# A change to a kernel

A Trainium2 kernel in raw Bass. Each change is traced through the code before it is run; then its result is given, and at the end why.

## The inputs

The reference program's inputs, by name, type and shape:

~~~text
L0_attn_hidden_states: float32 [4, 512, 256]
L0_attn_Wq: float32 [256, 256]
L0_attn_bq: float32 [256]
L0_attn_Wk: float32 [256, 64]
L0_attn_bk: float32 [64]
L0_attn_Wv: float32 [256, 64]
L0_attn_bv: float32 [64]
L0_attn_Wo: float32 [256, 256]
L0_attn_bo: float32 [256]
L0_ffn_ln_w: float32 [256]
L0_ffn_ff_ln_w: float32 [256]
L0_ffn_wq: float32 [256, 2048]
L0_ffn_wk: float32 [256, 512]
L0_ffn_wv: float32 [256, 512]
L0_ffn_wo: float32 [2048, 256]
L0_ffn_wg: float32 [256, 16]
L0_ffn_w1: float32 [16, 256, 256]
L0_ffn_w3: float32 [16, 256, 256]
L0_ffn_w2: float32 [16, 256, 256]
L1_attn_q_kernel: float32 [256, 2048]
L1_attn_k_kernel: float32 [256, 512]
L1_attn_v_kernel: float32 [256, 512]
L1_attn_out_kernel: float32 [2048, 256]
L1_ffn_in_gamma: float32 [256]
L1_ffn_in_beta: float32 [256]
L1_ffn_agg_w: float32 [256, 256]
L1_ffn_agg_b: float32 [256]
L1_ffn_pn_gamma: float32 [256]
L1_ffn_pn_beta: float32 [256]
L1_ffn_d1_w: float32 [256, 1024]
L1_ffn_d1_b: float32 [1024]
L1_ffn_d2_w: float32 [1024, 256]
L1_ffn_d2_b: float32 [256]
L1_ffn_bc_w: float32 [256, 256]
L1_ffn_bc_b: float32 [256]
L1_ffn_gate_w: float32 [256, 256]
L1_ffn_gate_b: float32 [256]
L1_ffn_out_gamma: float32 [256]
L1_ffn_out_beta: float32 [256]
~~~

## The kernel

This version passes the check below. Parts that the changes do not touch are left out, as marked.

~~~python
import itertools
import numpy as np
import concourse.bass as bass
from concourse import mybir
from contextlib import ExitStack
P = 128
B, S, D = 4, 512, 256
T = S // P
NT = B * T
KC = D // P
E, TOPK, H = 16, 4, 256
HC = H // P
KV = 4
NEG = -1e30
LN_EPS, RMS_EPS, FFN_EPS = 1e-5, 1e-5, 1e-6
BANK = 512
NU = 4
QW = 512
KW = 128
WQKV = QW + 2 * KW
SH, SKV, SD = 32, 8, 8
KD = SKV * SD
PARTS = 3
# ... lines 24 to 27 left out
GATES, TOKEN = D, D + E
CAP = B * S
SPARE = E * CAP
BLOCKS = B * S * TOPK // P + E - 1
LATER = BLOCKS - E
EW = 3 * KC * H
# ... lines 34 to 37 left out
I32, U32 = mybir.dt.int32, mybir.dt.uint32
ALU, ACT, AX = mybir.AluOpType, mybir.ActivationFunctionType, mybir.AxisListType
class Count:
    def __init__(self, sem):
        self.sem, self.n = sem, 0
    def up(self, by=1):
        self.n += by
        return (self, self.n)
# ... lines 46 to 50 left out
    def wait_ge(self, *values):
        flat, most = list(values), {}
        while flat:
            v = flat.pop()
            if isinstance(v, list):
                flat.extend(v)
            elif v is not None and v[1] > max(self.met.get(v[0], 0), most.get(v[0], 0)):
                most[v[0]] = v[1]
        for count, value in most.items():
            self.eng.wait_ge(count.sem, value)
            self.met[count] = value
class Own:
    def __init__(self, made):
        self.made, self.n = made, 0
    def turn(self):
# ... lines 66 to 71 left out
        self.before, self.full, self.free = (bank.empty, bank.uses - 1), (bank.filled, bank.uses), (bank.empty, bank.uses)
# ... lines 73 to 78 left out
    def take(self):
        self.n += 1
        return Use(self.banks[(self.n - 1) % len(self.banks)])
class Slot:
    def __init__(self, ap, after):
        self.ap, self.after, self.users = ap, after, []
class Ring:
    def __init__(self, aps):
        self.slots, self.n = [Slot(a, []) for a in aps], 0
    def take(self):
        i = self.n % len(self.slots)
        self.slots[i] = Slot(self.slots[i].ap, self.slots[i].users)
        self.n += 1
        return self.slots[i]
class Step:
    def __init__(self, kind, of=None):
        self.kind, self.of = kind, of
# ... lines 96 to 103 left out
class Plan:
    def __init__(self, nc, io, out, ctx):
        self.nc, self.io, self.out, self.ctx = nc, io, out, ctx
        self.order = []
        self.scalar_made, self.vector_made, self.pool_made = (self.count(n) for n in ("scalar_made", "vector_made", "pool_made"))
        banks = [ctx.enter_context(nc.psum_tensor(f"bank{i}", [P, BANK], F32)) for i in range(8)]
        self.banks = [Bank(b[:, :], self.count(f"bank{i}_filled"), self.count(f"bank{i}_empty")) for i, b in enumerate(banks)]
        top = self.allocator(ctx, "g")
        self.res = top("res", [P, NT, D])
        self.ident = top("ident", [P, P])
        self.identb = top("identb", [P, P], BF16)
        self.half = top("minus_half", [P, NT])
# ... lines 116 to 124 stand in the diff
        self.wg = top("wg", [P, KC, E])
        self.sorted_read = self.summed_read = None
        self.parts_saved = nc.dram_tensor("parts_saved", (2, PARTS, D + KD, S), BF16, kind="Internal").ap()
        self.saved = [None] * B
        self.res_ready = [None] * NT
        self.values_weighed = self.count("values_weighed")
    def count(self, name):
        return Count(self.ctx.enter_context(self.nc.semaphore(name)))
# ... lines 133 to 136 left out
    def step(self, kind, of=None):
        s = Step(kind, of)
        self.order.append(s)
        return s
# ... lines 141 to 143 left out
        s.made = [self.pool_made.up() for _ in range(3)]
# ... lines 145 to 153 left out
        s.b, s.count = b, self.count(f"res_loaded{b}")
# ... lines 155 to 157 left out
        s.after = [(b.empty, b.uses) for b in self.banks]
# ... lines 159 to 161 left out
    def fetch(self, pieces):
        s = self.step("fetch")
        i = self.stage.n % 2
        slot = self.stage.take()
        s.pieces = [(view(slot.ap[rows, :]), src) for rows, view, src in pieces]
        s.count, s.after = self.stage_loaded[i], slot.after
        slot.loaded = s.count.up(16 * len(pieces))
        return slot
    def split(self, slot, width, hi, lo, after=None):
        s = self.step("split")
        s.raw, s.hi, s.lo, s.loaded, s.after = slot.ap[:, 0:width], hi, lo, slot.loaded, after
# ... lines 173 to 180 left out
        n.read = []
# ... lines 182 to 184 left out
        s.norm, s.tiles, s.eps, s.ready, s.after = norm, tiles, eps, ready, norm.read
        s.summed = [self.vector_made.up() for _ in tiles]
        s.aggregated = [self.vector_made.up() for _ in tiles]
        s.padded, s.rooted = self.vector_made.up(), self.pool_made.up()
        norm.read = [s.padded]
        return s.rooted
    def feature_major(self, srcs, ready, ring, hi, lo, scale=None, scale_ready=None, after=None):
        made, turned = [], []
# ... lines 193 to 203 left out
    def attention(self, ph, wide, roomy, ahead):
# ... lines 205 to 207 left out
        A = Phase()
        A.wide = wide
        A.hd = hd = 128 if wide else 64
        A.nk = nk = KW // hd
# ... lines 212 to 214 left out
        A.scale = 1.0 / float(np.sqrt(hd))
# ... lines 216 to 219 left out
        def fetch_o(c):
            rows = KV * hd
# ... lines 222 to 229 left out
        A.n_all = sb("n_tiles", [P, 4 * D])
# ... lines 231 to 233 left out
        A.w_hi, A.w_lo = (sb(f"w_{s}", [P, 2, KC * WQKV], F32R) for s in ("hi", "lo"))
        A.o_hi, A.o_lo = (sb(f"o_{s}", [P, 2, KV * D], F32R) for s in ("hi", "lo"))
        A.cs, A.sn = sb("cos", [P, T, hd]), sb("sin", [P, T, hd])
        A.lnw = sb("lnw", [P, KC])
        A.mask = sb("mask", [P, 2 * P], BF16)
# ... lines 239 to 241 left out
        s.after, s.count = fence, self.count(f"p{ph}_const")
        s.cos, s.sin = (io["rope1_cos"], io["rope1_sin"]) if wide else (io["rope0_cos"], io["rope0_sin"])
        s.norm_w = None if wide else io["L0_ffn_ln_w"]
        A.const = s.count.up(32 if wide else 48)
        s.zeroed, s.right, A.masked = (self.pool_made.up() for _ in range(3))
# ... lines 247 to 256 left out
        A.aT_hi, A.aT_lo = (sb(f"aT_{s}", [P, B, KC, S], F32R) for s in ("hi", "lo"))
# ... lines 258 to 266 left out
        small = Ring([sb(f"small{i}", [P, 3, KV])[:, :, :] for i in range(3)])
        norm = self.norm_buffers(sb, "ln")
        A.r2 = sb("rms", [P, T])
        n_tile = Ring([A.n_all[:, i * D:(i + 1) * D] for i in range(4)])
        n_s = 2 if wide else 3
        sring, tring, wring = (Banks(self.banks[i:j]) for i, j in ((0, n_s), (n_s, n_s + 2), (n_s + 2, 8)))
        aT_ready, r2_read = {}, [None]
        def norm_batch(b):
            tiles = [b * T + t for t in range(T)]
            ready = [self.res_ready[i] for i in tiles]
            rooted = self.statistics(norm, [self.res[:, i, :] for i in tiles], LN_EPS, ready)
# ... lines 278 to 296 left out
            made, turned = yield from self.feature_major([x.ap for x in s.slots], s.made, tring, A.aT_hi[:, b], A.aT_lo[:, b],
# ... lines 298 to 385 left out
        def turn(o, kt):
# ... lines 387 to 407 left out
        def project_out(wd):
            o = wd.os[0]
            s = self.step("project_out", A)
            s.o, s.hi, s.lo, s.use = o, wd.hi, wd.lo, wring.take()
            s.ready = [wd.use.free, o_ready[o.c]]
            wd.hi.users.append(s.use.full)
            wd.lo.users.append(s.use.full)
            o_used[o.c] = s.use.full
            s.i = o.b * T + o.t
            s.res_ready = self.res_ready[s.i]
            self.res_ready[s.i] = s.use.free
# ... lines 419 to 425 stand in the diff
                try:
                    return next(routing[0])
                except StopIteration:
                    routing.pop(0)
        routing, done = [], []
        units = [(c, b) for c in range(NU) for b in range(B)]
        normed = {b: norm_batch(b) for b in range(B)}
        made = Phase()
        for n_piece, _ in enumerate(prepare(0, 0, made)):
# ... lines 435 to 438 left out
        for n_u, (c, b) in enumerate(units):
# ... lines 440 to 451 left out
            pieces = 8 * T // (KV * len(steps))
            def beside():
# ... lines 454 to 459 stand in the diff
            if not wide and (c, b) == (NU - 1, 0):
                self.routed = self.router(ph, A.rows, A.n_all, [x.users for x in n_tile.slots] + [self.sorted_clear], self.sorted_clear)
# ... lines 462 to 512 left out
        self.routing = itertools.chain(*routing)
# ... lines 514 to 516 left out
        s.zeroed, A.blanked = self.pool_made.up(), self.vector_made.up()
        s.after = self.tables_made
        A.blank_count = self.count(f"p{ph}_blanked")
    def clear(self, A, e):
        s = self.step("clear", A)
        s.e, s.after = e, self.sorted_read
        self.sorted_clear = A.blank_count.up(16)
    def router(self, ph, rows, b, w_free, sorted_clear):
        R = Phase()
        R.rows = Ring(rows)
        R.hT = Ring([b[:, 0:2 * D]])
        R.lnw, at = b[:, 2 * D:3 * D], 3 * D
        def small(n):
# ... lines 530 to 532 left out
        R.ms, R.rs = small(2), small(2)
        R.ext = small(2 * (E + 4)).rearrange("p (t e) -> p t e", t=2)
        R.rep = small(2 * (E + 4)).rearrange("p (t e) -> p t e", t=2)
        R.top8 = small(16).rearrange("p (t e) -> p t e", t=2)
        R.ex, R.sel, R.pos = (small(2 * E).rearrange("p (t e) -> p t e", t=2) for _ in range(3))
        R.selb = small(E).bitcast(BF16).rearrange("p (t e) -> p t e", t=2)
        R.gs = small(4).rearrange("p (a t) -> p a t", a=2)
        R.place = Ring([small(8).bitcast(U32).rearrange("p (t k) -> p t k", t=2) for _ in range(2)])
        R.most = small(16).rearrange("p (t e) -> p t e", t=2)
        s = self.step("router", R)
        s.count, s.after, s.tables = self.count(f"p{ph}_lnw"), w_free, self.tables_made
        R.lnw_loaded = s.count.up(16)
        R.sentinels = [self.vector_made.up() for _ in range(4)][-1]
        s.padded = [self.vector_made.up() for _ in rows]
        R.started = self.vector_made.up()
        R.clear = sorted_clear
        R.saved = [self.count(f"p{ph}_summed{i}") for i in range(2)]
        R.sent = [self.count(f"p{ph}_sent{i}") for i in range(len(rows))]
        R.free = w_free
        R.n, R.read, R.all_saved, R.all_sent = 0, Phase(), [], []
        R.read.norm = R.read.small = None
        R.counted = R.started
        return R
    def route(self, R, tiles, ring, wait):
# ... lines 557 to 611 stand in the diff
        stack = ExitStack()
        sb = self.allocator(stack, f"p{ph}", ("left", "right")[ph % 2])
        yield
        A = Phase()
        R = self.routed
        fence = self.fence()
        A.w = sb("w", [P, E, EW])
        A.jump = sb("jump", [P, TOPK * TOPK - 1])
        A.upto = sb("upto", [P, E, E])
        A.day = sb("day", [P, 2])
        A.start = sb("start", [P, 2, E])
        A.iota = sb("iota", [P, 2 + 2 * E + TOPK * TOPK - 1], I32)
        h_in = Ring([sb(f"h_in{i}", [P, ROW])[:, :] for i in range(6)])
        hT = Ring([sb(f"hT{i}", [P, D])[:, :] for i in range(2)])
# ... lines 626 to 629 left out
        A.gate = sb("gate", [P, LATER])
        A.pick = sb("pick", [P, E])
        A.over = sb("over", [P, E, TOPK * TOPK - 1])
        A.cnt, A.ov, A.end, A.beg, A.lo, A.inn, A.w1 = (sb(n, [P, E]) for n in ("cnt", "ov", "end", "beg", "lo", "inn", "w1"))
        A.cum = sb("cum", [P, E, E])
        A.three, A.sums, A.list = sb("three", [P, 3, E]), sb("sums", [P, 3]), sb("list", [P, 2])
        A.li = sb("li", [1, 2 * P], I32)
        A.which = sb("which", [P, LATER + 1, E], BF16)
        A.one = sb("one", [P, LATER + 1, E])
        A.xin = sb("xin", [P, NT, D])
        upring, turnring, yring = Banks(self.banks[0:2]), Banks(self.banks[2:6]), Banks(self.banks[6:8])
# ... lines 641 to 647 stand in the diff
        s.iotas = [self.pool_made.up() for _ in range(5)]
        A.tables = [self.vector_made.up() for _ in range(3)]
        def weights(e):
# ... lines 651 to 654 left out
        pieces = self.routing
        for _ in pieces:
            pass
        self.boundary = list(self.boundary) + R.all_sent
# ... lines 659 to 685 left out
        def aturn_block(i):
# ... lines 687 to 689 left out
            o.act.users.append(o.at.full)
        def down_block(i):
            o = block[i]
            s = self.step("block_down", A)
            s.o, o.down, o.y = o, yring.take(), y.take()
# ... lines 695 to 706 stand in the diff
            s.steps = [self.vector_made.up() for _ in range(15)]
            return s.steps
        def spread_list(counted):
            s = self.step("list_spread", A)
            s.counted, s.turned, s.uses = counted, turnring.take(), [turnring.take() for _ in range(2)]
            s.whiched = self.vector_made.up()
            A.rows_listed = A.offsets_listed = s.turned.free
            A.gates_listed = s.uses[1].free
        counted = count_blocks()
# ... lines 716 to 718 left out
        turn_block(1)
        for i in range(BLOCKS):
            if i == 4:
# ... lines 722 to 731 stand in the diff
            if i:
                aturn_block(i - 1)
            up_block(i, 1)
# ... lines 735 to 738 left out
            if i + 2 < BLOCKS:
                turn_block(i + 2)
        aturn_block(BLOCKS - 1)
# ... lines 742 to 750 stand in the diff
    def small_attention(self, ph, ahead):
        io = self.io
        stack = ExitStack()
        sb = self.allocator(stack, f"p{ph}", ("left", "right")[ph % 2])
        A = Phase()
        PRE = "L0_attn_"
        WW = D + 2 * KD + D
        A.w_hi, A.w_lo = (sb(f"w_{s}", [P, KC, WW], F32R) for s in ("hi", "lo"))
        A.bq, A.bk = sb("bq", [P, D // P]), sb("bk", [KD, 1])
        A.bv, A.bo = sb("bv", [P, KD]), sb("bo", [P, D])
        def put(c0, n):
            return lambda a: a[:, 0:KC * WW].rearrange("p (c n) -> p c n", c=KC)[:, :, c0:c0 + n]
        slot = self.fetch([(slice(0, P), put(0, D), chunks(io[PRE + "Wq"])),
# ... lines 764 to 767 left out
        s.after, s.count = self.boundary, self.count(f"p{ph}_const")
# ... lines 769 to 773 left out
        A.q_st = [sb("q_st0", [P, SH, S], BF16)]
        A.k_st = [sb(f"k_st{i}", [P, SKV, S], BF16) for i in range(2)]
        A.fill = sb("fill", [PARTS, 2, S], BF16)
# ... lines 777 to 780 left out
        s.count, s.v_aug = self.count(f"p{ph}_ones"), [x.ap for x in v_aug.slots]
        zeroed, filled, A.ones = [s.zeroed[-1]], s.filled[-1], s.count.up(32)
        s.v_zeroed, s.v_made = [], []
        for _ in range(2):
            s.v_zeroed.append(self.pool_made.up())
            s.v_made.append(self.pool_made.up())
        A.v_filled = s.v_made[-1]
        uT_hi, uT_lo = (Ring([sb(f"uT_{s}{i}", [P, KC, S], F32R)[:, :, :] for i in range(1)]) for s in ("hi", "lo"))
        q32 = Ring([sb(f"q32_{i}", [P, S])[:, :] for i in range(2)])
        A.r32 = sb("r32", [P, S])
# ... lines 791 to 793 left out
        A.nmax = sb("nmax", [P, 2, T, 8])
        A.nm_p = [sb(f"nm_p{i}", [8, PARTS, S], BF16) for i in range(2)]
        A.nm_r = sb("nm_r", [8, S])
# ... lines 797 to 801 left out
        norm = self.norm_buffers(sb, "ln")
        n_tile = Ring([sb(f"n_tile{i}", [P, D])[:, :] for i in range(4)])
        sring, tring = Banks(self.banks[0:3]), Banks(self.banks[3:5])
        oring, wring = Banks(self.banks[5:6]), Banks(self.banks[6:8])
# ... lines 806 to 809 left out
        def prelude(b):
            tiles = [b * T + t for t in range(T)]
            ready = [self.res_ready[i] for i in tiles]
            rooted = self.statistics(norm, [self.res[:, i, :] for i in tiles], LN_EPS, ready)
            yield
            slots, made = [], []
# ... lines 816 to 825 left out
            u_ready, turned = yield from self.feature_major([x.ap for x in slots], made, wring, uh.ap, ul.ap,
# ... lines 827 to 829 left out
            saved = []
# ... lines 831 to 945 left out
        def tail(b):
            oh, ol = oT_hi.take(), oT_lo.take()
            otm = o_tm_of[b]
            o_ready, turned = yield from self.feature_major([otm.ap[:, t, :] for t in range(T)], [o_made[b]] * T, wring,
# ... lines 950 to 960 left out
        for _ in prelude(0):
# ... lines 962 to 965 left out
        for _ in range(LEAD):
# ... lines 967 to 989 left out
        for _ in tail(B - 1):
            pass
        stack.close()
    def thought(self, ph, final, roomy, ahead):
# ... lines 994 to 996 left out
        A = Phase()
        PRE = "L1_ffn_"
        slot = self.fetch([(slice(0, P), lambda a: a[:, 0:KC * D].rearrange("p (c n) -> p c n", c=KC),
# ... lines 1000 to 1003 left out
        A.gw_hi, A.gw_lo = (sb(f"gw_{s}", [P, KC * D], F32R) for s in ("hi", "lo"))
        A.agg, A.bc = sb("agg", [P, KC, D]), sb("bc", [P, KC, D])
        A.d1, A.d2 = sb("d1", [P, KC, HH]), sb("d2", [P, HN, D])
        A.d1b = sb("d1b", [P, HN])
        A.gb, A.og, A.ob = sb("gb", [P, D]), sb("og", [P, D]), sb("ob", [P, D])
# ... lines 1009 to 1012 left out
        first, const = s.first.up(64), s.count.up(16 * 11)
# ... lines 1014 to 1027 left out
        norm_last, norm, nrm4 = (self.norm_buffers(sb, "ll", tiles=B), self.norm_buffers(sb, "ln", tiles=T - 1),
                                 self.norm_buffers(sb, "l4", parts=B, tiles=1))
        norm_out = [self.norm_buffers(sb, f"lo{i}") for i in range(2)]
        wring, cring = Banks(self.banks[0:6]), Banks(self.banks[6:8])
        u_ready, g_ready = {}, {}
        def layer_norm(stats, tiles):
            ready = [self.res_ready[i] for i in tiles]
            rooted = self.statistics(stats, [self.res[:, i, :] for i in tiles], LN_EPS, ready)
# ... lines 1036 to 1073 left out
        def ln4(dst, src, ready, gamma, beta, loaded):
            rooted = self.statistics(nrm4, [src], FFN_EPS, [ready])
# ... lines 1076 to 1081 left out
        read = {"tT": None, "hid": None, "hid2": None}
# ... lines 1083 to 1124 left out
        gated = [self.scalar_made.up() for _ in range(NT)]
# ... lines 1126 to 1186 left out
def tensor_program(pe, plan):
# ... lines 1188 to 1191 left out
    for s in plan.order:
# ... lines 1193 to 1249 left out
        elif s.kind == "weigh":
            first = s.os[0]
# ... lines 1252 to 1421 left out
def scalar_program(act, plan):
    w = Gate(act)
    made = plan.scalar_made.sem
    for s in plan.order:
# ... lines 1426 to 1492 left out
        elif s.kind == "sigmoids":
            for i in range(NT):
                w.wait_ge(s.ready[i])
                act.activation(A.gt[:, i, :], A.gt[:, i, :], ACT.Sigmoid).then_inc(made)
        elif s.kind == "broadcast":
            w.wait_ge(s.use.full)
# ... lines 1499 to 1510 stand in the diff
            w.wait_ge(s.less)
            act.activation(A.ex[:, 0:s.n, :], A.ex[:, 0:s.n, :], ACT.Exp).then_inc(made)
# ... lines 1513 to 1518 left out
        elif s.kind == "block_turn":
            o = s.o
            w.wait_ge(o.turned.full, o.hT.after)
            act.activation(o.hT.ap, o.turned.ap[:, 0:D], ACT.Copy).then_inc(o.turned.free[0].sem)
# ... lines 1523 to 1526 left out
def vector_program(dve, plan):
    w = Gate(dve)
    made = plan.vector_made.sem
    res = plan.res
    for s in plan.order:
# ... lines 1532 to 1697 left out
        elif s.kind == "thought_out":
            n = s.norm
            w.wait_ge(s.rooted, s.halved)
            for t in range(T):
                u = A.u[:, s.b * T + t, :]
                dve.scalar_tensor_tensor(u, u, n.mv[:, t, 0:1], A.og[:, :], ALU.subtract, ALU.mult).then_inc(made)
            for t in range(T):
                i = s.b * T + t
                w.wait_ge(s.scaled[t], s.res_ready[t])
                dve.scalar_tensor_tensor(res[:, i, :], A.u[:, i, :], n.rs[:, t:t + 1], res[:, i, :],
                                         ALU.mult, ALU.add).then_inc(made)
# ... lines 1709 to 1711 left out
        elif s.kind == "blank":
            w.wait_ge(s.zeroed, s.after)
            dve.tensor_copy(A.blank[:, TOKEN:TOKEN + 1].bitcast(I32), plan.token[:, NT:NT + 1]).then_inc(made)
        elif s.kind == "router":
            w.wait_ge(s.after, s.tables)
            for k in range(4):
                dve.memset(A.ext[:, :, E + k], SENT[k]).then_inc(made)
# ... lines 1719 to 1731 stand in the diff
                                         ALU.mult, ALU.mult).then_inc(made)
        elif s.kind == "route_pick":
            n = s.n
# ... lines 1735 to 1740 left out
            dve.tensor_tensor(A.ex[:, 0:n, :], A.ext[:, 0:n, 0:E], A.top8[:, 0:n, 0:1].to_broadcast([P, n, E]),
# ... lines 1742 to 1744 left out
            for t in range(n):
                dve.match_replace(A.rep[:, t, :], A.top8[:, t, :], A.ext[:, t, :], 3.0e38).then_inc(made)
            w.wait_ge(s.replaced[-1])
# ... lines 1748 to 1774 stand in the diff
            dve.tensor_copy(A.day[:, :], A.iota[:, 0:2]).then_inc(made)
            dve.tensor_copy(A.start[:, :, :], A.iota[:, 2:2 + 2 * E].rearrange("p (k e) -> p k e", k=2)).then_inc(made)
            dve.tensor_copy(A.jump[:, :], A.iota[:, 2 + 2 * E:]).then_inc(made)
        elif s.kind == "list_counts":
            done = iter(s.steps)
            def step():
                t = next(done)
                return t
            w.wait_ge(s.counted, s.tables)
            dve.tensor_tensor(A.cnt[:, :], plan.next_row[:, :], plan.first_row[:, :], ALU.subtract).then_inc(made)
            w.wait_ge(step())
            dve.tensor_tensor(A.over[:, :, :], A.cnt[:, :].unsqueeze(2).to_broadcast([P, E, TOPK * TOPK - 1]),
                              A.jump[:, :].unsqueeze(1).to_broadcast([P, E, TOPK * TOPK - 1]), ALU.is_gt).then_inc(made)
            w.wait_ge(step())
            dve.tensor_reduce(A.ov[:, :], A.over[:, :, :], axis=AX.X, op=ALU.add).then_inc(made)
            w.wait_ge(step())
            dve.tensor_tensor(A.cum[:, :, :], A.ov[:, :].unsqueeze(1).to_broadcast([P, E, E]), A.upto[:, :, :], ALU.mult).then_inc(made)
            w.wait_ge(step())
            dve.tensor_reduce(A.end[:, :], A.cum[:, :, :], axis=AX.X, op=ALU.add).then_inc(made)
# ... lines 1794 to 1809 left out
        elif s.kind == "list_spread":
            n = LATER + 1
            w.wait_ge(s.counted[-1])
            dve.tensor_tensor(A.which[:, :, :], plan.ident[:, 0:n].unsqueeze(2).to_broadcast([P, n, E]),
                              A.inn[:, :].unsqueeze(1).to_broadcast([P, n, E]), ALU.mult).then_inc(made)
            w.wait_ge(s.turned.full)
            dve.tensor_copy(A.li[:, :], s.turned.ap[0:1, 0:2 * P]).then_inc(s.turned.free[0].sem)
        elif s.kind == "block_up" and s.half:
            o = s.o
            w.wait_ge(o.silued, o.act.after)
            dve.tensor_tensor(o.act.ap, o.up.ap[:, H:2 * H], o.silu.ap, ALU.mult).then_inc(o.up.free[0].sem)
# ... lines 1821 to 1824 left out
        elif s.kind == "block_down":
            o = s.o
            if o.i < E:
                gate = o.slot.ap[:, GATES + o.i:GATES + o.i + 1]
            else:
                d = o.i - E
                w.wait_ge(o.loaded, o.gated)
                dve.tensor_tensor_reduce(A.pick[:, :], o.slot.ap[:, GATES:GATES + E], A.one[:, d, :], 1.0, 0.0,
# ... lines 1833 to 1841 stand in the diff
def pool_program(pool, plan):
    w = Gate(pool)
    made = plan.pool_made.sem
    own = Own(plan.pool_made)
    for s in plan.order:
# ... lines 1847 to 1849 left out
        elif s.kind == "constants":
            w.wait_ge(own.turn())
            pool.memset(plan.ident[:, :], 0.0).then_inc(made)
            w.wait_ge(own.turn())
            pool.memset(plan.identb[:, :], 0.0).then_inc(made)
            w.wait_ge(*s.zeroed)
            for m in (plan.ident, plan.identb):
                w.wait_ge(own.turn())
# ... lines 1858 to 1895 left out
        elif s.kind == "k_rotate":
# ... lines 1897 to 1900 left out
            to = s.tm.ap[:, QW:QW + nk * P].rearrange("p (g r d) -> p g r d", g=nk, r=nk)
# ... lines 1902 to 1931 left out
        elif s.kind == "thought_constants":
            w.wait_ge(own.turn())
            pool.memset(A.sel[:, :, :], 0.0).then_inc(made)
            w.wait_ge(s.zeroed)
            w.wait_ge(own.turn())
            pool.affine_select(out=A.sel[:, :, :], in_=A.sel[:, :, :], compare_op=ALU.not_equal, fill=1.0, base=0,
                               pattern=[[-1, B], [0, P]], channel_multiplier=1).then_inc(made)
        elif s.kind == "gate_bias":
            w.wait_ge(*s.ready)
            for i in s.tiles:
                w.wait_ge(own.turn())
                pool.tensor_tensor(plan.res[:, i, :], plan.res[:, i, :], A.ob[:, :], ALU.add).then_inc(made)
        elif s.kind == "weight":
            w.wait_ge(*s.ready)
            for i in range(s.b * T, (s.b + 1) * T):
                w.wait_ge(own.turn())
                pool.tensor_tensor(A.gt[:, i, :], A.gt[:, i, :], A.bcast[:, s.b, :], ALU.mult).then_inc(made)
        elif s.kind == "blank":
            w.wait_ge(own.turn())
# ... lines 1951 to 1962 stand in the diff
                                            x.ap, None).then_inc(s.sent[t].sem, 16)
        elif s.kind == "expert_tables":
            w.wait_ge(s.after, own.turn())
            pool.memset(A.upto[:, :, :], 1.0).then_inc(made)
            w.wait_ge(own.turn())
# ... lines 1968 to 1970 left out
            for pattern, base, step in (([[0, 1]], 0, 1), ([[0, 1]], 0, P), ([[CAP, E]], P - SPARE, 0), ([[EW, E]], 0, 0),
                                        ([[P, TOPK * TOPK - 1]], P, 0)):
                w.wait_ge(own.turn())
                pool.iota(A.iota[:, at:at + pattern[0][1]], pattern, base, step).then_inc(made)
# ... lines 1975 to 1982 stand in the diff
    io, res = plan.io, plan.res
    x_tiles = io["L0_attn_hidden_states"].rearrange("b (t p) d -> (b t) p d", p=P)
    for s in plan.order:
        A = s.of
        if s.kind == "load":
            tiles = slice(s.b * T, s.b * T + T)
            sp.dma_start(res[:, tiles, :], x_tiles[tiles].rearrange("t p d -> p t d")).then_inc(s.count.sem, 16)
        elif s.kind == "fetch":
            w.wait_ge(*s.after)
            for dst, src in s.pieces:
                sp.dma_start(dst, src).then_inc(s.count.sem, 16)
        elif s.kind == "attention_constants":
            w.wait_ge(*s.after)
            sp.dma_start(A.cs[:, :, :], s.cos.rearrange("(t p) d -> p t d", p=P)).then_inc(s.count.sem, 16)
            sp.dma_start(A.sn[:, :, :], s.sin.rearrange("(t p) d -> p t d", p=P)).then_inc(s.count.sem, 16)
# ... lines 1998 to 2004 left out
        elif s.kind == "small_constants":
            PRE = "L0_attn_"
# ... lines 2007 to 2023 left out
        elif s.kind == "small_stack":
            qs, ks, saved = A.q_st[s.b % 2], A.k_st[s.b % 2], plan.parts_saved[s.b % 2]
# ... lines 2026 to 2028 left out
            for a in range(PARTS):
                for m in range(PARTS):
                    rows = cols((a * PARTS + m) * SD, SD)
                    sp.dma_start(ks[rows, :, :], saved[m, D:D + KD, :].rearrange("(g d) n -> d g n", d=SD)).then_inc(s.count.sem, 16)
                    sp.dma_start(qs[rows, :, :], saved[a, 0:D, :].rearrange("(h d) n -> d h n", d=SD)).then_inc(s.count.sem, 16)
        elif s.kind == "thought_constants":
            PRE = "L1_ffn_"
# ... lines 2036 to 2047 left out
            for m, k in ((A.gb, "gate_b"), (A.og, "out_gamma"), (A.ob, "out_beta")):
                sp.dma_start(m[:, :], row(k).to_broadcast([P, D])).then_inc(s.count.sem, 16)
            sp.dma_start(A.bc[:, :, :], chunks(io[PRE + "bc_w"])).then_inc(s.count.sem, 16)
        elif s.kind == "thought_last":
            w.wait_ge(s.ready)
            sp.dma_start(A.last[:, :], A.u[P - 1:P, T - 1:NT:T, :]).then_inc(s.count.sem, 16)
        elif s.kind == "thought_out" and s.final:
            tiles = slice(s.b * T, (s.b + 1) * T)
            w.wait_ge(s.made[-1])
            sp.dma_start(plan.out[s.b].rearrange("(t p) d -> p t d", p=P), res[:, tiles, :]).then_inc(s.count.sem, 16)
        elif s.kind == "stored":
            w.wait_ge(s.stored)
        elif s.kind == "constants":
            sp.dma_start(plan.wg[:, :, :], chunks(io["L0_ffn_wg"])).then_inc(s.wg_count.sem, 16)
        elif s.kind == "clear":
            rows = slice(s.e * CAP, (s.e + 1) * CAP) if s.e < E else slice(SPARE, SPARE + P)
            to = plan.sorted[rows, :].rearrange("(j p) n -> p j n", p=P)
            w.wait_ge(A.blanked, s.after)
            sp.dma_start(to, A.blank[:, :].unsqueeze(1).to_broadcast([P, CAP // P if s.e < E else 1, ROW])).then_inc(A.blank_count.sem, 16)
# ... lines 2067 to 2076 stand in the diff
            down = A.w[:, s.e, 2 * KC * H:EW].rearrange("p (c n) -> p c n", c=HC)
            w.wait_ge(s.after)
            sp.dma_start(up[:, 0], chunks(io["L0_ffn_w1"][s.e])).then_inc(s.count.sem, 16)
            sp.dma_start(up[:, 1], chunks(io["L0_ffn_w3"][s.e])).then_inc(s.count.sem, 16)
            sp.dma_start(down, chunks(io["L0_ffn_w2"][s.e])).then_inc(s.count.sem, 16)
        elif s.kind == "block_load":
            o = s.o
            w.wait_ge(s.after, o.slot.after)
            if o.i < E:
                at = o.i * CAP
            else:
                w.wait_ge(s.list)
# ... lines 2089 to 2102 stand in the diff
    plan.whole()
    with nc.Block() as block:
        block.sync(lambda sp: sync_program(sp, plan))
# ... lines 2106 to 2124 left out
def kernel(**inputs):
# ... lines 2126 to 2129 left out
    for name, value in {**inputs, **_rope_tables()}.items():
        a = np.ascontiguousarray(value)
        arrays[f"in_{name}"] = a
        io[name] = nc.dram_tensor(f"in_{name}", a.shape, mybir.dt.from_np(a.dtype), kind="ExternalInput").ap()
# ... lines 2134 to 2137 left out
~~~

## The check

Each version is built for the chip and then run in the instruction-level simulator with its race detector on. The run must end, and the outputs must be finite and agree with the reference within bounds. A version can fail by a data race, a semaphore race, a deadlock, NaN or inf, wrong values, a read of memory that it has not written, or a refusal by the build. The simulator fills memory that was never written with NaN and refuses most reads of bytes that still belong to an earlier tile. The race detector takes semaphore waits and drains, with what follows from them, as order. Queue order serves between TensorE's matmuls and transposes, except in the row-tile case below; on another engine it does not order a compute instruction's write after an earlier compute instruction's read, whatever the distance. It also counts as data races, when nothing orders them, two engines on one PSUM bank and 32-partition quadrant, reads included; two matmuls from different row tiles of one tiling mode into one bank and quadrant; and two Pool instructions in which different Q7 cores both read or both write the same 16 partitions, the cores being counted from each operand's start partition. A wait on an engine's compute instruction covers its earlier compute instructions. Most reads of SBUF or PSUM bytes last written under another tensor's name are refused, padding included.

## Change 1, to the kernel above

~~~diff
--- before.py
+++ after.py
@@ -116,9 +116,10 @@
         mem = [top(f"stage{i}", [P, 1536]) for i in range(2)]
         self.stage = Ring([m[:, :] for m in mem])
         self.stage_loaded = [self.count(f"stage{i}_loaded") for i in range(2)]
-        self.res_saved = nc.dram_tensor("res_saved", (NT, P, D), F32, kind="Internal").ap()
+        self.first_sum = nc.dram_tensor("first_sum", (B * S + P, D), F32, kind="Internal").ap()
+        self.second_sum = nc.dram_tensor("second_sum", (B * S + P, D), F32, kind="Internal").ap()
+        self.res_saved = self.second_sum[0:B * S, :].rearrange("(t p) d -> t p d", p=P)
         self.sorted = nc.dram_tensor("sorted", (SPARE + P, ROW), F32, kind="Internal").ap()
-        self.summed = nc.dram_tensor("summed", (B * S + P, D), F32, kind="Internal").ap()
         self.earlier, self.every = top("earlier", [P, P], BF16), top("every", [P, P], BF16)
         self.first_row, self.next_row = top("first_row", [P, E]), top("next_row", [P, E])
         self.token, self.row_ids = top("token", [P, NT + 1], I32), top("row_ids", [P, E], I32)
@@ -419,7 +420,7 @@
             if not wide and o.c == NU - 1:
                 done.append(s.i)
                 if o.t % 2 or o.b == B - 1 and o.t == 2:
-                    routing.append(self.route(self.routed, list(done), wring, 0 if (o.b, o.t) == (B - 1, T - 1) else 4))
+                    routing.append(self.route(self.routed, list(done), wring, 0 if (o.b, o.t) == (B - 1, T - 1) else 3))
                     done.clear()
         def route_on():
             while routing:
@@ -454,6 +455,7 @@
                 route_on()
                 for _ in range(pieces):
                     next(back, None)
+                route_on()
             if not wide and NU <= n_u < 3 * B:
                 for e in range(2 * (n_u - NU), min(E + 1, 2 * (n_u - NU) + 3) if n_u == 3 * B - 1 else 2 * (n_u - NU) + 2):
                     self.clear(A, e)
@@ -557,55 +559,73 @@
         for _ in range(wait):
             yield
         n = len(tiles)
-        s = self.step("route_norm", R)
-        s.tiles, s.ready, s.after, s.free = tiles, [self.res_ready[i] for i in tiles], R.read.norm, R.free
+        s = self.step("route_square", R)
+        s.tiles, s.ready, s.after = tiles, [self.res_ready[i] for i in tiles], R.read.norm
         s.kept, s.keep_after = R.saved[R.n % 2], self.summed_read
         R.all_saved.append(s.kept.up(16))
-        s.squared = [self.scalar_made.up() for _ in tiles]
-        s.padded, s.rooted = self.vector_made.up(), self.pool_made.up()
-        s.slots = [R.rows.take() for _ in tiles]
-        s.named = [self.vector_made.up() for _ in tiles]
-        s.made = [self.vector_made.up() for _ in tiles]
-        R.read.norm = made = s.made[-1]
-        slots = s.slots
+        s.slots = slots = [R.rows.take() for _ in tiles]
+        s.squared = squared = [self.scalar_made.up() for _ in tiles]
         for i in tiles:
             self.res_ready[i] = [self.res_ready[i], R.all_saved[-1]]
         yield
+        s = self.step("route_mean", R)
+        s.tiles, s.squared, s.slots = tiles, squared, slots
+        s.padded = padded = self.vector_made.up()
+        s.named = [self.vector_made.up() for _ in tiles]
+        yield
+        s = self.step("route_root", R)
+        s.n, s.padded, s.after = n, padded, R.read.norm
+        s.rooted = rooted = self.pool_made.up()
+        yield
+        s = self.step("route_scale", R)
+        s.tiles, s.rooted, s.slots = tiles, rooted, slots
+        R.read.norm = made = [self.vector_made.up() for _ in tiles][-1]
+        yield
         s = self.step("route_turn", R)
-        s.slots, s.ready, s.use, s.hT = slots, made, ring.take(), R.hT.take()
-        turned, hT = s.use.free, s.hT
+        s.slots, s.ready, s.use = slots, made, ring.take()
+        turn = s.use
+        yield
+        s = self.step("route_turned", R)
+        s.n, s.use, s.hT = n, turn, R.hT.take()
+        hT = s.hT
         yield
         s = self.step("route_logits", R)
-        s.n, s.hT, s.ready, s.use = n, hT, turned, ring.take()
+        s.n, s.hT, s.ready, s.use = n, hT, turn.free, ring.take()
         hT.users.append(s.use.full)
         logits = s.use
+        yield
         s = self.step("route_pick", R)
-        s.n, s.use, s.after, s.slots = n, logits, R.read.small, slots
+        s.n, s.use, s.after = n, logits, R.read.small
         s.maxed = [self.vector_made.up() for _ in tiles]
         s.less, s.exped, s.tailed = self.vector_made.up(), self.scalar_made.up(), self.vector_made.up()
         s.replaced = [self.vector_made.up() for _ in tiles]
-        s.selected, s.picked, s.masked, s.total, s.inverted = (self.vector_made.up() for _ in range(5))
-        s.gated = [self.vector_made.up() for _ in tiles]
-        picked, gated = s.picked, s.gated
+        s.selected, s.picked = self.vector_made.up(), self.vector_made.up()
+        picked, exped = s.picked, s.exped
         yield
         s = self.step("route_rank", R)
         s.n, s.ready, s.use = n, picked, ring.take()
         ranks = s.use
+        yield
         s = self.step("route_place", R)
-        s.n, s.use, s.counted, s.slots, s.gated, s.place = n, ranks, R.counted, slots, gated, R.place.take()
-        s.offset, s.chosen = self.vector_made.up(), self.vector_made.up()
+        s.n, s.use, s.counted, s.slots, s.exped, s.place = n, ranks, R.counted, slots, exped, R.place.take()
+        place = s.place
+        s.offset, s.masked, s.chosen, s.total = (self.vector_made.up() for _ in range(4))
         s.most = [self.vector_made.up() for _ in tiles]
-        s.placed = self.vector_made.up()
+        s.inverted, s.placed = self.vector_made.up(), self.vector_made.up()
+        s.gated = [self.vector_made.up() for _ in tiles]
         R.counted, R.read.small = s.use.free, [s.placed, s.use.free]
-        s.clear = R.clear
+        ready = [s.placed, s.gated]
+        yield
+        s = self.step("route_send", R)
+        s.slots, s.place, s.ready, s.clear = slots, place, ready, R.clear
         s.sent = []
         for x in slots:
-            k = (R.rows.n - n + len(s.sent)) % len(R.sent)
+            k = R.rows.slots.index(x)
             s.sent.append(R.sent[k])
-            x.sent = R.sent[k].up(16 * TOPK)
-            x.users.append(x.sent)
-            s.place.users.append(x.sent)
-            R.all_sent.append(x.sent)
+            sent = R.sent[k].up(16 * TOPK)
+            x.users.append(sent)
+            place.users.append(sent)
+            R.all_sent.append(sent)
         R.n += 1
     def experts(self, ph, ahead):
         io = self.io
@@ -641,7 +661,6 @@
         A.w_count = [self.count(f"p{ph}_w{e}") for e in range(E)]
         w_ready = [c.up(48) for c in A.w_count]
         h_loaded = [self.count(f"p{ph}_h{i}") for i in range(6)]
-        A.x_count = self.count(f"p{ph}_x")
         s = self.step("expert_tables", A)
         s.after = fence
         s.upto = [self.pool_made.up() for _ in range(2)]
@@ -695,12 +714,11 @@
             o.aT.users.append(o.down.full)
             o.gated = A.gates_listed if i >= E else None
             o.picked = self.vector_made.up() if i >= E else None
-            s.count, s.before = A.add_count[i % 2], A.added
-            s.first = R.all_saved
-            A.added = s.count.up(16)
-            o.y.users.append(A.added)
-            o.slot.users.append(A.added)
-        A.add_count, A.added = [self.count(f"p{ph}_add{i}") for i in range(2)], None
+            s.count, s.before = A.add_count[i % 2], A.added[i % 2]
+            A.added[i % 2] = s.count.up(16)
+            o.y.users.append(A.added[i % 2])
+            o.slot.users.append(A.added[i % 2])
+        A.add_count, A.added = [self.count(f"p{ph}_add{i}") for i in range(2)], [list(R.all_saved), list(self.saved)]
         def count_blocks():
             s = self.step("list_counts", A)
             s.R, s.counted, s.tables = R, R.counted, A.tables
@@ -722,10 +740,6 @@
                 spread_list(counted)
             if i + 4 < E:
                 weights(i + 4)
-            if i == E:
-                s = self.step("expert_x", A)
-                s.saved, s.count = list(self.saved), A.x_count
-                A.x_loaded = s.count.up(16)
             if i == BLOCKS - 8:
                 ahead()
             up_block(i, 0)
@@ -742,9 +756,9 @@
         down_block(BLOCKS - 1)
         for b in range(B):
             s = self.step("expert_sum", A)
-            s.b, s.count, s.added = b, self.count(f"p{ph}_sum{b}"), A.added
+            s.b, s.count, s.added = b, self.count(f"p{ph}_sum{b}"), list(A.added)
             s.res_ready = [self.res_ready[b * T + t] for t in range(T)]
-            s.loaded = self.summed_read = s.count.up(16)
+            s.loaded = self.summed_read = s.count.up(32)
             for t in range(T):
                 self.res_ready[b * T + t] = self.vector_made.up()
         stack.close()
@@ -1499,12 +1513,12 @@
             act.activation(A.bcast[:, s.b, :], s.use.ap[:, 0:D], ACT.Copy).then_inc(s.use.free[0].sem)
         elif s.kind == "router":
             w.wait_ge(s.after)
-        elif s.kind == "route_norm":
+        elif s.kind == "route_square":
             for t, i in enumerate(s.tiles):
                 w.wait_ge(s.ready[t], s.after, s.slots[t].after)
                 act.activation(s.slots[t].ap[:, 0:D], plan.res[:, i, :], ACT.Square, accum_out=A.ms[:, t:t + 1]).then_inc(made)
-        elif s.kind == "route_turn":
-            n = len(s.slots) * D
+        elif s.kind == "route_turned":
+            n = s.n * D
             w.wait_ge(s.use.full, s.hT.after)
             act.activation(s.hT.ap[:, 0:n], s.use.ap[:, 0:n], ACT.Copy).then_inc(s.use.free[0].sem)
         elif s.kind == "route_pick":
@@ -1719,13 +1733,14 @@
             for x in A.rows.slots:
                 dve.memset(x.ap[:, TOKEN + 1:ROW], 0.0).then_inc(made)
             dve.tensor_copy(plan.next_row[:, :], plan.first_row[:, :]).then_inc(made)
-        elif s.kind == "route_norm":
+        elif s.kind == "route_mean":
             n = len(s.tiles)
             w.wait_ge(s.squared[-1])
             dve.tensor_scalar(A.ms[:, 0:n], A.ms[:, 0:n], 1.0 / D, RMS_EPS, ALU.mult, ALU.add).then_inc(made)
             for t, i in enumerate(s.tiles):
                 w.wait_ge(s.slots[t].after)
                 dve.tensor_copy(s.slots[t].ap[:, TOKEN:TOKEN + 1].bitcast(I32), plan.token[:, i:i + 1]).then_inc(made)
+        elif s.kind == "route_scale":
             for t, i in enumerate(s.tiles):
                 w.wait_ge(s.rooted, A.lnw_loaded)
                 dve.scalar_tensor_tensor(s.slots[t].ap[:, 0:D], plan.res[:, i, :], A.rs[:, t:t + 1], A.lnw,
@@ -1748,27 +1763,27 @@
             dve.tensor_tensor(A.sel[:, 0:n, :], A.rep[:, 0:n, 0:E], A.ext[:, 0:n, 0:E], ALU.not_equal).then_inc(made)
             w.wait_ge(s.selected)
             dve.tensor_copy(A.selb[:, 0:n, :], A.sel[:, 0:n, :]).then_inc(made)
-            w.wait_ge(s.exped)
-            dve.tensor_tensor(A.ex[:, 0:n, :], A.ex[:, 0:n, :], A.sel[:, 0:n, :], ALU.mult).then_inc(made)
-            w.wait_ge(s.masked)
-            dve.tensor_reduce(A.gs[:, 0, 0:n], A.ex[:, 0:n, :], axis=AX.X, op=ALU.add).then_inc(made)
-            w.wait_ge(s.total)
-            dve.reciprocal(A.gs[:, 1, 0:n], A.gs[:, 0, 0:n]).then_inc(made)
-            w.wait_ge(s.inverted)
-            for t in range(n):
-                dve.tensor_scalar(s.slots[t].ap[:, GATES:GATES + E], A.ex[:, t, :], A.gs[:, 1, t:t + 1], None, ALU.mult).then_inc(made)
         elif s.kind == "route_place":
             n = s.n
             w.wait_ge(s.use.full, s.counted, s.place.after)
             dve.tensor_tensor(A.pos[:, 0:n, :], s.use.ap[:, 0:n * E].rearrange("p (t e) -> p t e", t=n),
                               plan.next_row[:, :].unsqueeze(1).to_broadcast([P, n, E]), ALU.add).then_inc(made)
+            w.wait_ge(s.exped)
+            dve.tensor_tensor(A.ex[:, 0:n, :], A.ex[:, 0:n, :], A.sel[:, 0:n, :], ALU.mult).then_inc(made)
             w.wait_ge(s.offset)
             dve.tensor_tensor(A.pos[:, 0:n, :], A.pos[:, 0:n, :], A.sel[:, 0:n, :], ALU.mult).then_inc(made)
+            w.wait_ge(s.masked)
+            dve.tensor_reduce(A.gs[:, 0, 0:n], A.ex[:, 0:n, :], axis=AX.X, op=ALU.add).then_inc(made)
             w.wait_ge(s.chosen)
             for t in range(n):
                 dve.max(A.most[:, t, :], A.pos[:, t, :]).then_inc(made)
+            w.wait_ge(s.total)
+            dve.reciprocal(A.gs[:, 1, 0:n], A.gs[:, 0, 0:n]).then_inc(made)
             w.wait_ge(s.most[-1])
             dve.tensor_scalar(s.place.ap[:, 0:n, :], A.most[:, 0:n, 0:TOPK], -1.0, None, ALU.add).then_inc(made)
+            w.wait_ge(s.inverted)
+            for t in range(n):
+                dve.tensor_scalar(s.slots[t].ap[:, GATES:GATES + E], A.ex[:, t, :], A.gs[:, 1, t:t + 1], None, ALU.mult).then_inc(made)
             dve.tensor_tensor(plan.next_row[:, :], plan.next_row[:, :], s.use.ap[:, 2 * E:3 * E], ALU.add).then_inc(s.use.free[0].sem)
         elif s.kind == "expert_tables":
             w.wait_ge(s.iotas[-1])
@@ -1833,9 +1848,12 @@
                                          ALU.mult, ALU.add, A.gate[:, d:d + 1]).then_inc(made)
                 gate = A.gate[:, d:d + 1]
             w.wait_ge(o.down.full, o.loaded, o.picked, o.y.after)
-            dve.tensor_scalar(o.y.ap, o.down.ap[:, 0:D], gate, None, ALU.mult).then_inc(o.down.free[0].sem)
+            if o.i % 2:
+                dve.tensor_scalar(o.y.ap, o.down.ap[:, 0:D], gate, 0.5, ALU.mult, ALU.mult).then_inc(o.down.free[0].sem)
+            else:
+                dve.tensor_scalar(o.y.ap, o.down.ap[:, 0:D], gate, None, ALU.mult).then_inc(o.down.free[0].sem)
         elif s.kind == "expert_sum":
-            w.wait_ge(s.loaded, A.x_loaded)
+            w.wait_ge(s.loaded)
             for t in range(T):
                 i = s.b * T + t
                 dve.scalar_tensor_tensor(res[:, i, :], res[:, i, :], 0.5, A.xin[:, i, :], ALU.mult, ALU.add).then_inc(made)
@@ -1951,12 +1969,12 @@
             pool.memset(A.blank[:, :], 0.0).then_inc(made)
         elif s.kind == "router":
             w.wait_ge(s.after)
-        elif s.kind == "route_norm":
-            n = len(s.tiles)
+        elif s.kind == "route_root":
+            n = s.n
             w.wait_ge(s.padded, s.after, own.turn())
             pool.tensor_tensor(A.rs[:, 0:n], A.ms[:, 0:n], plan.half[:, 0:n], ALU.pow).then_inc(made)
-        elif s.kind == "route_place":
-            w.wait_ge(s.clear, s.placed, *s.gated)
+        elif s.kind == "route_send":
+            w.wait_ge(s.clear, *s.ready)
             for t, x in enumerate(s.slots):
                 for k in range(TOPK):
                     pool.indirect_dma_start(plan.sorted[:, :], bass.IndirectOffsetOnAxis(s.place.ap[:, t, k:k + 1], 0),
@@ -1975,8 +1993,9 @@
                 at += pattern[0][1]
         elif s.kind == "block_down":
             o = s.o
-            w.wait_ge(o.down.free, s.before, s.first)
-            pool.indirect_dma_start(plan.summed[:, :], bass.IndirectOffsetOnAxis(o.slot.ap[:, TOKEN:TOKEN + 1].bitcast(U32), 0),
+            w.wait_ge(o.down.free, s.before)
+            to = plan.second_sum if o.i % 2 else plan.first_sum
+            pool.indirect_dma_start(to[:, :], bass.IndirectOffsetOnAxis(o.slot.ap[:, TOKEN:TOKEN + 1].bitcast(U32), 0),
                                     o.y.ap, None, compute_op=ALU.add).then_inc(s.count.sem, 16)
 def sync_program(sp, plan):
     w = Gate(sp)
@@ -2067,10 +2086,10 @@
         elif s.kind == "router":
             w.wait_ge(s.after)
             sp.dma_start(A.lnw, io["L0_ffn_ff_ln_w"].rearrange("(a n) -> a n", a=1).to_broadcast([P, D])).then_inc(s.count.sem, 16)
-        elif s.kind == "route_norm":
+        elif s.kind == "route_square":
             t0, n = s.tiles[0], len(s.tiles)
             w.wait_ge(*s.ready, s.keep_after)
-            sp.dma_start(plan.summed[t0 * P:(t0 + n) * P, :].rearrange("(t p) d -> p t d", p=P),
+            sp.dma_start(plan.first_sum[t0 * P:(t0 + n) * P, :].rearrange("(t p) d -> p t d", p=P),
                          res[:, t0:t0 + n, :]).then_inc(s.kept.sem, 16)
         elif s.kind == "expert_weights":
             up = A.w[:, s.e, 0:2 * KC * H].rearrange("p (c i n) -> p i c n", c=KC, i=2)
@@ -2089,14 +2108,12 @@
                 d = o.i - E
                 at = sp.value_load(A.li[0:1, d:d + 1], min_val=0, max_val=SPARE)
             sp.dma_start(o.slot.ap, plan.sorted[bass.ds(at, P), :]).then_inc(s.count.sem, 16)
-        elif s.kind == "expert_x":
-            w.wait_ge(*s.saved)
-            sp.dma_start(A.xin[:, :, :], plan.res_saved.rearrange("t p d -> p t d")).then_inc(s.count.sem, 16)
         elif s.kind == "expert_sum":
             tiles = slice(s.b * T, (s.b + 1) * T)
-            w.wait_ge(s.added, *s.res_ready)
-            sp.dma_start(res[:, tiles, :], plan.summed[s.b * T * P:(s.b + 1) * T * P, :].rearrange("(t p) d -> p t d", p=P)
+            w.wait_ge(*s.added, *s.res_ready)
+            sp.dma_start(res[:, tiles, :], plan.first_sum[s.b * T * P:(s.b + 1) * T * P, :].rearrange("(t p) d -> p t d", p=P)
                          ).then_inc(s.count.sem, 16)
+            sp.dma_start(A.xin[:, tiles, :], plan.res_saved[tiles].rearrange("t p d -> p t d")).then_inc(s.count.sem, 16)
 def build(nc, io, out):
     ctx = ExitStack()
     plan = Plan(nc, io, out, ctx)
~~~

### Trace

1. Hunks in order.
- DRAM: `summed` becomes `first_sum`; `second_sum` is added, and `res_saved` becomes a view of its rows 0 to 2047.
- Attention: route delay 4 becomes 3, and a second `route_on()` follows the `back` pieces.
- `route`: five emitted pieces become eleven steps (square, mean, root, scale, turn, turned, logits, pick, rank, place, send). Gate arithmetic moves from pick to place.
- Experts: `x_count` and `expert_x` go. `A.added` becomes a pair by block parity. `expert_sum` loads `res` and `xin` on one count, up by 32.
- Engine programs: ACT, DVE, Pool and SP follow those steps. Odd blocks multiply by 0.5, and the scatter picks its sum by parity.

2. Arithmetic of the two sums. `first_sum` starts as the residual from `route_square` and gets even blocks. `second_sum` starts as the saved input and gets odd blocks times 0.5. The last line is `res*0.5 + xin`, so it gives 0.5(residual + even) + input + 0.5·odd, equal to the old 0.5·summed + x. Only the rounding order changes.

3. Scatter chains. Block 0: `s.before = A.added[0]`, the list of `R.all_saved`; then `A.added[0]` is (add0, 16). Block 1: before is `list(self.saved)`; then (add1, 16). Block 2 waits add0 ≥ 16 and makes 32. BLOCKS = 2048·4/128 + 15 = 79, so block 78 is even: add0 ends at 16·40 = 640 and add1 at 16·39 = 624. Can adjacent accumulates lose each other's writes? Blocks 0 and 1 target different DRAM tensors, and same-parity ones wait for full completion, as the Trainium skill requires for accumulating DMAs. `wait_ge` flattens nested lists, so the list-valued first entries are legal. All routing generators are drained by `for _ in pieces` before these lists are copied, so `all_saved` is complete.

4. Rows 2048 to 2175 of both sums are spare. No printed line initialises them, and `expert_sum` reads only rows 0 to 2047. The old `summed` had the same spare rows, and every use of that name stood in the diff, none of them an initialisation; `second_sum` takes the same kind of accumulate there. No NaN reaches rows that are read.

5. `expert_sum`. SP does `w.wait_ge(*s.added, *s.res_ready)`, which needs add0 ≥ 640 and add1 ≥ 624, then issues two DMAs of 16 each. DVE waits for 32, so no partial mix can satisfy it. The removed SP wait on `self.saved` is replaced by block 1's Pool wait, reached through add1. Could SP wait on a low `R.saved` value while later increments are unordered? SP has already waited for block 0's completion through `o.slot.after` at block 6 (the ring holds six slots), and block 0 waited for all saves. This is ordered.

6. The odd scale: `tensor_scalar(y, down, gate, 0.5, mult, mult)` has one PSUM tensor input, one `[P,1]` pointer and one immediate, written to SBUF. That is legal, and the instruction count stays one, so the bank's free count holds.

7. Counter order in mean and scale. Mean reserves padded, then n named; the DVE issues one `tensor_scalar`, then n copies. Scale reserves n and issues n. Root reserves one Pool count and issues one. `R.read.norm` changes only at scale, so square and root both see the previous route's value. `A.ms` and `A.rs` are protected from rewriting.

8. Counter order in place, n = 2: offset, masked, chosen, total, most×2, inverted, placed, gated×2. DVE issues pos add, ex·sel, pos·sel, reduce, max×2, reciprocal, place write, gates×2, then the `next_row` add on the bank's free. This matches one for one. Each dependent read has its wait: `s.exped` before ex·sel, `s.offset` before pos·sel, `s.masked` before the reduce, `s.chosen` before max, `s.total` before reciprocal, `s.most[-1]` before the place write, `s.inverted` before gates. `A.sel` was already covered by `s.selected` in pick.

9. Do the late gate reads race with the next pick's write of `A.ex`? `R.read.small = [s.placed, s.use.free]`; the free comes from the `next_row` add, after the gates, and a wait on it covers earlier DVE instructions. The next pick carries it as `s.after`; the line that waits on it is left out. Pool's send waits for `[s.placed, s.gated]`, so rows and offsets are complete.

10. Slot identity: `R.rows.slots.index(x)` needs x still current. `route_on` advances only `routing[0]` until exhausted, and the chain at the end is sequential too, so no other route takes rows in between. For batch 3 the generators carry tiles (0,1), (2), (3); the index still names each ring position. `place.users` is appended at send, before a later `R.place.take()`.

11. Bank ring held over yields. Non-wide gives `n_s = 3`, so wring is banks 5, 6, 7. Turn now fills a bank in one step and ACT frees it in a later one; logits/pick and rank/place also have yields between. Could three wring takes fall in one gap? The third would wait for the bank while its consumer stood ahead of `route_turned` on ACT, a cycle. `project_out` takes one; the takes inside `back` and between calls of `beside` stand in omitted lines. The extra `route_on()` shortens each gap, leaving `pieces` of `back` on one side and the rest on the other. No printed line shows three takes in one gap. This stays open, not shown to fail.

12. Remaining accesses. `hT` is taken at turned; its `after` is the previous logits' full, and logits waits for `turn.free`. The dropped `s.free` had no use in the four printed route_norm bodies; whether PE's `route_turn` reads `s.hT` is in omitted lines, though its job is only the PSUM transposes. Leftover routes finish before `R.all_sent` joins the boundary, and each send follows its route's place write and gate writes. `first_sum` rewrites wait for `summed_read` and for `res_ready`.

13. Weighing: values, counts and waits close in every printed place. The riskiest new access is the accumulate into `second_sum` over the saved input, closed by `[list(R.all_saved), list(self.saved)]` with the two-value wait in `expert_sum`. The residual risk is a deadlock through three wring takes in a gap of step 11. The forecast is that the version passes.

Verdict before the run: it passes the check (chance of passing: 77 in 100).

### Result

The version passed the check. It also gave the right result on a Trainium2 chip.

## Why change 1 passed

A near version deadlocked:

~~~text
DeadlockException: Deadlock detected!
simulate(): machine quiescent with 6 timeline(s) still parked — deadlock:
  Core 0: PL waits for SP, SP waits for PL.
  Core 0: PL is stuck at I-3332 (EventSemaphore, just before kernel.py:1998): p3_saved3 (Sem180) is 0 and must be >= 16. SP I-1344 (DMACopy, kernel.py:2023) would add 16, but comes 493 instructions after I-182, where SP is stuck.
  Core 0: SP is stuck at I-182 (DMACopy, kernel.py:2110): p1_add1 (Sem162) is 0 and must be >= 16. PL I-3336 (DMACopy, kernel.py:1998) would add 16, but comes 3 instructions after I-3332, where PL is stuck; 38 more instructions would add to it.
[cut]
~~~

From that version to this one:

~~~diff
--- before.py
+++ after.py
@@ -719,5 +719,5 @@
             o.y.users.append(A.added[i % 2])
             o.slot.users.append(A.added[i % 2])
-        A.add_count, A.added = [self.count(f"p{ph}_add{i}") for i in range(2)], [R.all_saved, self.saved]
+        A.add_count, A.added = [self.count(f"p{ph}_add{i}") for i in range(2)], [list(R.all_saved), list(self.saved)]
         def count_blocks():
             s = self.step("list_counts", A)
~~~

The place that could most easily break is the first odd block's wait. `s.before = A.added[i % 2]` is stored while planning, but `plan.whole()` finishes before any engine program reads it. `list(self.saved)` copies the entries as they stand in the expert phase, so Pool waits for the saves of the input that `second_sum` accumulates onto.

In the near version, `A.added` holds `self.saved` itself, the list made once as `[None] * B`. A later attention phase then replaces its entries; that store is left out, but the message shows the result. Pool waits for `p3_saved3` ≥ 16, a phase 3 count. SP I-1344 would raise it, 493 instructions after I-182. SP is parked there on `p1_add1` ≥ 16, which Pool I-3336 would raise after the stuck I-3332. I-182 is likely block 7's load: six `h_in` slots make it reuse block 1's, whose users include `A.added[1]`. One block plus "38 more instructions" gives the 39 odd blocks.

The deciding rule comes from the code, confirmed by the message: a stored wait list must be frozen if the plan mutates it before emission. `R.all_saved` is complete once `for _ in pieces` drains the routes, and no printed line changes it afterwards, so its copy looks harmless; removing only that copy is not run.

The trace in hindsight. The forecast was right. Step 3 decided it: it traced both chains and noted that the lists "are copied", but gave completeness of `all_saved` as the reason and did not ask whether `self.saved` changes before emission. Step 13 named the right line without that reason.

Step 1 is false: "five emitted pieces" were four (norm; turn; logits with pick; rank with place), holding six steps; the eleven new steps are counted correctly. The recounts of 79 blocks, 640 and 624 hold.

Steps 9, 11 and 12 leaned on left-out lines: the pick's wait, the `wring` takes in the gap, and the PE reader of `s.hT`. The pass settles that none fails in this version under the check; the chip result was right too.

To carry over. When a deferred plan stores a list as a wait condition, check whether later planning assigns into that same list before the programs are emitted, and whether the stored value is a copy.
